# A change to a kernel

A Trainium2 kernel in Tile for eight cores. Each change is traced through the code before it is run; then its result is given, and at the end why.

## The inputs

From the reference program:

~~~python
kernel_name = 'mk_xattn_ffn_d1_seqx_r4_ad5c67'
~~~

The reference program's inputs, by name, type and shape, before any split over the cores:

~~~text
x: bfloat16 [16, 256, 256]
ctx_1024: bfloat16 [16, 256, 256]
L0_xattn_Wq: bfloat16 [256, 256]
L0_xattn_bq: bfloat16 [256]
L0_xattn_Wk: bfloat16 [256, 256]
L0_xattn_bk: bfloat16 [256]
L0_xattn_Wv: bfloat16 [256, 256]
L0_xattn_bv: bfloat16 [256]
L0_xattn_Wo: bfloat16 [256, 256]
L0_xattn_bo: bfloat16 [256]
L0_ffn_clip_x: bfloat16 [1]
L0_ffn_clip_down: bfloat16 [1]
L0_ffn_w_gate: bfloat16 [704, 256]
L0_ffn_w_up: bfloat16 [704, 256]
L0_ffn_w_down: bfloat16 [256, 704]
~~~

## The kernel

This version passes the check below.

~~~python
import contextlib
from concourse import mybir
from concourse.libnrt import ArmIdentity, get_dma_mask_from_physical
BF = mybir.dt.bfloat16
F16 = mybir.dt.float16
F32 = mybir.dt.float32
I16 = mybir.dt.int16
AF = mybir.ActivationFunctionType
ALU = mybir.AluOpType
AX = mybir.AxisListType
EIGHT = ("core_a", "core_b", "hbm")
NARM = 256
def input_shard_spec():
    return {
        "x": (EIGHT, None, None),
        "ctx_1024": (EIGHT, None, None),
        "L0_ffn_w_gate": (EIGHT, None),
        "L0_ffn_w_up": (EIGHT, None),
        "L0_ffn_w_down": (EIGHT, None),
    }
def kernel(tc, ins, outs):
    nc = tc.nc
    V, S, G, T, SY = nc.vector, nc.scalar, nc.gpsimd, nc.tensor, nc.sync
    place = {}
    for k in range(NARM):
        a = ArmIdentity(k, n=NARM)
        place[a.pa.node_id, a.logical] = a.pa
    es = contextlib.ExitStack()
    with es:
        cp = es.enter_context(tc.sbuf_pool(name="cp", bufs=1))
        pp = es.enter_context(tc.psum_pool(name="pp", bufs=2))
        psc = es.enter_context(tc.psum_pool(name="psc", bufs=2))
        pav = es.enter_context(tc.psum_pool(name="pav", bufs=2))
        wp = es.enter_context(tc.sbuf_pool(name="wp", bufs=2))
        ep = es.enter_context(tc.sbuf_pool(name="ep", bufs=5))
        def tile(shape, dt, name):
            return cp.tile(shape, dt, name=name)
        def bank(dt, n):
            return pp.tile([128, n], dt, name="bank", tag="bank")
        wall = [tile([128, 8, 88], BF, f"wall{i}") for i in range(4)]
        wdall = tile([128, 8, 192], BF, "wdall")
        gall = [tile([128, 8, 1], F32, f"gall{i}") for i in range(2)]
        yall = [tile([128, 8, 256], BF, f"yall{i}") for i in range(4)]
        yown = [tile([128, 256], BF, f"yown{i}") for i in range(4)]
        xt = tile([128, 2, 2, 256], BF, "xt")
        ct = tile([128, 2, 2, 256], BF, "ct")
        wk = tile([128, 2, 256], BF, "wk")
        wq = tile([128, 2, 256], BF, "wq")
        wv = tile([128, 2, 256], BF, "wv")
        wo = tile([128, 2, 256], BF, "wo")
        bcb = tile([128, 3, 2], BF, "bcb")
        borow = tile([1, 256], BF, "borow")
        clipb = tile([128, 2], BF, "clipb")
        wg = tile([88, 256], BF, "wg")
        wu = tile([88, 256], BF, "wu")
        wd = tile([32, 704], BF, "wd")
        es.enter_context(tc.manual_schedule())
        xin = ins["x"].rearrange("b (p j) c -> p b j c", j=2)
        cin = ins["ctx_1024"].rearrange("b (p j) c -> p b j c", j=2)
        wr = lambda n: ins["L0_xattn_" + n].rearrange("(o p) c -> p o c", p=128)
        col = lambda n: ins["L0_xattn_" + n].rearrange("(g p) -> p g", p=128)
        SY.dma_start(out=xt[:, 0], in_=xin[:, 0])
        S.dma_start(out=ct[:, 0], in_=cin[:, 0])
        S.dma_start(out=wk[:], in_=wr("Wk"))
        SY.dma_start(out=wq[:], in_=wr("Wq"))
        SY.dma_start(out=wv[:], in_=wr("Wv"))
        S.preload_act_table_set("natural_log_exp_and_others")
        SY.dma_start(out=xt[:, 1], in_=xin[:, 1])
        SY.dma_start(out=ct[:, 1], in_=cin[:, 1])
        ones = tile([128, 128], BF, "ones")
        ident = tile([128, 128], BF, "ident")
        identh = tile([128, 128], F16, "identh")
        identf = tile([128, 128], F32, "identf")
        hmask = tile([128, 2], F32, "hmask")
        epst = tile([128, 1], F32, "epst")
        mhalf = tile([128, 2], F32, "mhalf")
        dum = tile([128, 256], BF, "dum")
        V.memset(ones[:], 1.0)
        G.affine_select(out=ident[:], in_=ones[:], pattern=[[-1, 128]], compare_op=ALU.is_equal, fill=0.0, base=0, channel_multiplier=1)
        G.dma_start(out=bcb[:, 1], in_=col("bk"))
        G.dma_start(out=bcb[:, 0], in_=col("bq"))
        V.memset(epst[:], 1e-5)
        V.memset(mhalf[:], -0.5)
        V.memset(dum[:], 0.0)
        wmx = tile([128, 3, 3], F32, "wmx")
        V.memset(wmx[:], 1.0)
        iv = ident[:].rearrange("p (i r d) -> p i r d", r=2, d=16)
        for r in range(2):
            V.tensor_reduce(out=hmask[:, r:r + 1], in_=iv[:, :, r, :], op=ALU.max, axis=AX.XY)
        va = tile([128, 2, 2, 16, 17], BF, "va")
        V.memset(va[:, :, :, :, 16:17], 1.0)
        V.tensor_copy(out=identh[:], in_=ident[:])
        V.tensor_copy(out=identf[:], in_=ident[:])
        cc = es.enter_context(tc.collective(
            replica_groups=[list(range(8))],
            shared_outs=[w[:] for w in wall] + [wdall[:]] + [g[:] for g in gall] + [y[:] for y in yall], sems=7))
        G.dma_start(out=bcb[:, 2], in_=col("bv"))
        G.dma_start(out=borow[:], in_=ins["L0_xattn_bo"].rearrange("(a c) -> a c", a=1))
        for i, n in enumerate(("clip_x", "clip_down")):
            G.dma_start(out=clipb[:, i:i + 1], in_=ins["L0_ffn_" + n].rearrange("(a c) -> a c", a=1).to_broadcast([128, 1]))
        SY.dma_start(out=wg[:], in_=ins["L0_ffn_w_gate"][:, :])
        SY.dma_start(out=wu[:], in_=ins["L0_ffn_w_up"][:, :])
        SY.dma_start(out=wd[:], in_=ins["L0_ffn_w_down"][:, :])
        SY.dma_start(out=wo[:], in_=wr("Wo"))
        cT = tile([128, 2, 2, 256], BF, "cT")
        xT = tile([128, 2, 4, 128], BF, "xT")
        kz = tile([128, 2, 2, 2, 256], BF, "kz")
        qT = tile([128, 4, 2, 128], BF, "qT")
        xn = tile([128, 4, 256], BF, "xn")
        bcf = tile([128, 3, 2], F32, "bcf")
        bkm = tile([128, 2, 2], F32, "bkm")
        X = lambda t: xt[:, t // 2, t % 2, :]
        st1 = tile([128, 4, 6], F32, "st1")
        mv1 = tile([128, 4, 2], F32, "mv1")
        rs1 = tile([128, 4], F32, "rs1")
        st2 = tile([128, 4, 6], F32, "st2")
        mv2 = tile([128, 4, 2], F32, "mv2")
        rs2 = tile([128, 4], F32, "rs2")
        def stats(src, st, mv, t):
            V.bn_stats(out=st[:, t, :], in_=src)
            V.bn_aggr(out=mv[:, t, :], in_=st[:, t, :])
        def rstd_act(mv, rs, t):
            S.activation(out=rs[:, t:t + 1], in_=mv[:, t, 1:2], func=AF.Ln, bias=epst[:])
            S.activation(out=rs[:, t:t + 1], in_=rs[:, t:t + 1], func=AF.Exp, scale=-0.5)
        def rstd_pool(mv, rs, t):
            G.tensor_scalar(out=rs[:, t:t + 1], in0=mv[:, t, 1:2], scalar1=1e-5, scalar2=None, op0=ALU.add)
            G.tensor_tensor(out=rs[:, t:t + 1], in0=rs[:, t:t + 1], in1=mhalf[:, 0:1], op=ALU.pow)
        def normalise(eng, dst, src, mv, rs, t):
            eng.tensor_scalar(out=dst, in0=src, scalar1=mv[:, t, 0:1], scalar2=rs[:, t:t + 1], op0=ALU.subtract, op1=ALU.mult)
        def transpose_w(w, dst, eng):
            tp = bank(BF, 512)
            v = tp[:].rearrange("p (a o) -> p a o", a=2)
            for a in range(2):
                for o in range(2):
                    T.transpose(v[:, a, o * 128:(o + 1) * 128], w[:, o, a * 128:(a + 1) * 128], ident[:])
            if eng is S:
                S.copy(out=dst[:], in_=v)
            else:
                V.tensor_copy(out=dst[:], in_=v)
        def transpose_ctx(b):
            tp = bank(BF, 512)
            v = tp[:].rearrange("p (a o) -> p a o", a=2)
            for j in range(2):
                for a in range(2):
                    T.transpose(v[:, a, j * 128:(j + 1) * 128], ct[:, b, j, a * 128:(a + 1) * 128], ident[:])
            return v
        def transpose_tok(src, dst, idt, dt, eng=None):
            tp = bank(dt, 256)
            v = tp[:].rearrange("p (a o) -> p a o", a=2)
            for a in range(2):
                T.transpose(v[:, a, :], src[:, a * 128:(a + 1) * 128], idt[:])
            if eng is S:
                S.copy(out=dst, in_=v)
            else:
                V.tensor_copy(out=dst, in_=v)
        def kproj(b, g):
            ps = bank(F32, 256)
            for a in range(2):
                T.matmul(ps[:], lhsT=wkT[:, a, g * 128:(g + 1) * 128], rhs=cT[:, a, b, :], start=(a == 0), stop=(a == 1))
            return ps
        def kevac(ps, b, g, eng):
            for r in range(2):
                if eng is S:
                    S.activation(out=kz[:, b, g, r, :], in_=ps[:], func=AF.Identity, scale=hmask[:, r:r + 1], bias=bkm[:, g, r:r + 1])
                else:
                    V.tensor_scalar(out=kz[:, b, g, r, :], in0=ps[:], scalar1=hmask[:, r:r + 1], scalar2=bkm[:, g, r:r + 1], op0=ALU.mult, op1=ALU.add)
        def qproj(t):
            ps = bank(F32, 256)
            for g in range(2):
                for a in range(2):
                    T.matmul(ps[:, g * 128:(g + 1) * 128], lhsT=wqT[:, a, g * 128:(g + 1) * 128], rhs=xT[:, a, t, :], start=(a == 0), stop=(a == 1))
            for g in range(2):
                V.tensor_scalar(out=qT[:, t, g, :], in0=ps[:, g * 128:(g + 1) * 128], scalar1=bcf[:, 0, g:g + 1], scalar2=None, op0=ALU.add)
        def vproj(b):
            ps = bank(F32, 512)
            for kc in range(2):
                for a in range(2):
                    T.matmul(ps[:, kc * 256:(kc + 1) * 256], lhsT=cT[:, a, b, kc * 128:(kc + 1) * 128], rhs=wvT[:, a, :], start=(a == 0), stop=(a == 1))
            V.tensor_copy(out=va[:, b, :, :, 0:16], in_=ps[:].rearrange("p (k h d) -> p k h d", k=2, h=16))
        sc, et, avt = {}, {}, {}
        def scores(n):
            t, g, hf = n // 4, (n // 2) % 2, n % 2
            b = t // 2
            sc[n] = psc.tile([128, 2, 2, 2, 128], F32, name="sc", tag="sc")
            for kc in range(2):
                for r in range(2):
                    for i in range(2):
                        p0 = 32 * (2 * hf + i)
                        T.matmul(sc[n][:, i, kc, r, :], lhsT=kz[p0:p0 + 32, b, g, r, kc * 128:(kc + 1) * 128], rhs=qT[p0:p0 + 32, t, g, :], start=True, stop=True)
        def expo(n):
            et[n] = ep.tile([128, 2, 2, 2, 128], BF, name="et", tag="et")
            S.activation(out=et[n][:], in_=sc[n][:], func=AF.Exp, scale=0.25)
        def attnv(n):
            t, g, hf = n // 4, (n // 2) % 2, n % 2
            if n % 4 == 0:
                avt[t] = pav.tile([128, 512], F32, name="av", tag="av")
            for i in range(2):
                for r in range(2):
                    h = 8 * g + 4 * hf + 2 * i + r
                    for kc in range(2):
                        T.matmul(avt[t][:, h * 17:(h + 1) * 17], lhsT=et[n][:, i, kc, r, :], rhs=va[:, t // 2, kc, h, :], start=(kc == 0), stop=(kc == 1))
        wkT = tile([128, 2, 256], BF, "wkT")
        wqT = tile([128, 2, 256], BF, "wqT")
        wvT = tile([128, 2, 256], BF, "wvT")
        woT = tile([128, 2, 256], BF, "woT")
        stats(X(0), st1, mv1, 0)
        rstd_act(mv1, rs1, 0)
        v = transpose_ctx(0)
        stats(X(1), st1, mv1, 1)
        transpose_w(wk, wkT, S)
        normalise(V, xn[:, 0], X(0), mv1, rs1, 0)
        V.tensor_copy(out=cT[:, :, 0, :], in_=v)
        for r in range(2):
            V.tensor_copy(out=bcf[:, r], in_=bcb[:, r])
        for r in range(2):
            V.tensor_scalar(out=bkm[:, :, r], in0=bcf[:, 1], scalar1=hmask[:, r:r + 1], scalar2=None, op0=ALU.mult)
        transpose_tok(xn[:, 0], xT[:, :, 0, :], ident, BF)
        transpose_w(wq, wqT, V)
        ps = kproj(0, 0)
        kevac(ps, 0, 0, S)
        rstd_act(mv1, rs1, 1)
        qproj(0)
        scores(0)
        ps = kproj(0, 1)
        scores(1)
        kevac(ps, 0, 1, V)
        normalise(V, xn[:, 1], X(1), mv1, rs1, 1)
        wsrc = [(wg, 88, 256), (wu, 88, 256), (wd, 32, 704)]
        wqi = [tile([p, n], I16, f"wqi{i}") for i, (w, p, n) in enumerate(wsrc)]
        wdq = [tile([p, n], BF, f"wdq{i}") for i, (w, p, n) in enumerate(wsrc)]
        mineW = [tile([128, 88], BF, f"mineW{i}") for i in range(4)]
        mineD = tile([128, 6, 32], BF, "mineD")
        def wmax(i):
            w, p, n = wsrc[i]
            V.tensor_reduce(out=wmx[:p, i, 0:1], in_=w[:], op=ALU.max, axis=AX.X, apply_absolute_value=True)
        def wscale():
            V.tensor_scalar(out=wmx[:, :, 1], in0=wmx[:, :, 0], scalar1=1.0 / 127.0, scalar2=None, op0=ALU.mult)
            V.reciprocal(out=wmx[:, :, 2], in_=wmx[:, :, 1])
        def wquant(i, eng):
            w, p, n = wsrc[i]
            eng.tensor_scalar(out=wqi[i][:], in0=w[:], scalar1=wmx[:p, i, 2:3], scalar2=None, op0=ALU.mult)
            eng.tensor_scalar(out=wdq[i][:], in0=wqi[i][:], scalar1=wmx[:p, i, 1:2], scalar2=None, op0=ALU.mult)
        def wtrans_gu():
            tp = bank(BF, 352)
            for i in range(2):
                for a in range(2):
                    o = (2 * i + a) * 88
                    T.transpose(tp[:, o:o + 88], wdq[i][:, a * 128:(a + 1) * 128], ident[:88, :88])
            for i in range(4):
                V.tensor_copy(out=mineW[i][:], in_=tp[:, i * 88:(i + 1) * 88])
        def wtrans_d():
            tp = bank(BF, 192)
            for k in range(5):
                T.transpose(tp[:, 32 * k:32 * k + 32], wdq[2][:, 128 * k:128 * k + 128], ident[:32, :32])
            for b in range(2):
                T.transpose(tp[64 * b:64 * b + 64, 160:192], wdq[2][:, 640:704], ident[:32, :32])
            V.tensor_copy(out=mineD[:].rearrange("p k h -> p (k h)"), in_=tp[:])
        def wbcast():
            for i in range(4):
                cc.remote_dma_broadcast_einops(wall[i][:], mineW[i][:], remote_sem=cc.sems[0], repeat="R p f -> S p R f")
            cc.remote_dma_broadcast_einops(wdall[:], mineD[:].rearrange("p k h -> p (k h)"), remote_sem=cc.sems[0], repeat="R p f -> S p R f")
            cc.wait_inc(cc.sems[0], 80, acquire=[w[:] for w in wall] + [wdall[:]])
        crow = tile([1, 256], BF, "crow")
        kk = tile([128, 2], F32, "kk")
        def biasrow():
            tp = bank(F32, 256)
            for a in range(2):
                T.matmul(tp[0:1, :], lhsT=bcb[:, 2, a:a + 1], rhs=woT[:, a, :], start=(a == 0), stop=False)
            T.matmul(tp[0:1, :], lhsT=ones[0:1, 0:1], rhs=borow[:], start=False, stop=True)
            V.tensor_copy(out=crow[:], in_=tp[0:1, :])
        def clips():
            S.activation(out=kk[:], in_=clipb[:], func=AF.Exp, scale=-1.0)
            V.tensor_scalar(out=kk[:], in0=kk[:], scalar1=1.0, scalar2=127.0, op0=ALU.add, op1=ALU.mult)
            V.reciprocal(out=kk[:], in_=kk[:])
        x1 = tile([128, 4, 256], F32, "x1")
        xh = tile([128, 4, 256], F16, "xh")
        xhT = tile([128, 2, 4, 128], F16, "xhT")
        am = tile([128, 4], F32, "am")
        ao = tile([128, 4, 256], BF, "ao")
        aT = tile([128, 2, 4, 128], BF, "aT")
        rd = tile([128, 4, 16, 1], F32, "rd")
        wops = {}
        def post_a(t):
            avv = avt[t][:, 0:272].rearrange("p (h d) -> p h d", h=16)
            V.reciprocal(out=rd[:, t], in_=avv[:, :, 16:17])
            V.tensor_tensor(out=ao[:, t, :].rearrange("p (h d) -> p h d", h=16), in0=avv[:, :, 0:16], in1=rd[:, t].to_broadcast([128, 16, 16]), op=ALU.mult)
        def post_b(t, eng=None):
            transpose_tok(ao[:, t], aT[:, :, t, :], ident, BF, eng)
        def post_c(t):
            ps = wops[t] = bank(F32, 256)
            T.matmul(ps[:], lhsT=ones[0:1, :], rhs=crow[:], start=True, stop=False)
            for a in range(2):
                T.matmul(ps[:], lhsT=aT[:, a, t, :], rhs=woT[:, a, :], start=False, stop=(a == 1))
            V.tensor_tensor(out=x1[:, t], in0=ps[:], in1=X(t), op=ALU.add)
            stats(x1[:, t], st2, mv2, t)
        def post_d(t):
            normalise(V, xh[:, t], x1[:, t], mv2, rs2, t)
        def post_e(t):
            V.tensor_reduce(out=am[:, t:t + 1], in_=xh[:, t], op=ALU.max, axis=AX.X, apply_absolute_value=True)
        def post_f(t, eng=None):
            transpose_tok(xh[:, t], xhT[:, :, t, :], identh, F16, eng)
        def ctx1():
            vv = transpose_ctx(1)
            V.tensor_copy(out=cT[:, :, 1, :], in_=vv)
        def kp1(g):
            kevac(kproj(1, g), 1, g, V)
        plan = {
            0: [lambda: transpose_tok(xn[:, 1], xT[:, :, 1, :], ident, BF), lambda: transpose_w(wv, wvT, V)],
            1: [lambda: qproj(1), lambda: vproj(0)],
            2: [lambda: stats(X(2), st1, mv1, 2), lambda: stats(X(3), st1, mv1, 3),
                lambda: rstd_pool(mv1, rs1, 2), lambda: rstd_pool(mv1, rs1, 3), ctx1],
            3: [lambda: normalise(V, xn[:, 2], X(2), mv1, rs1, 2), lambda: kp1(0), lambda: normalise(G, xn[:, 3], X(3), mv1, rs1, 3)],
            4: [lambda: transpose_tok(xn[:, 2], xT[:, :, 2, :], ident, BF), lambda: wmax(0), lambda: qproj(2)],
            5: [lambda: wmax(1), lambda: transpose_w(wo, woT, V)],
            6: [lambda: post_a(0), lambda: kp1(1), biasrow],
            7: [lambda: post_b(0), lambda: wmax(2), wscale, lambda: wquant(0, G), lambda: wquant(1, V), lambda: wquant(2, V)],
            8: [lambda: post_c(0), lambda: rstd_pool(mv2, rs2, 0), lambda: vproj(1)],
            9: [lambda: transpose_tok(xn[:, 3], xT[:, :, 3, :], ident, BF), lambda: post_d(0), lambda: qproj(3)],
            10: [lambda: post_a(1), lambda: post_f(0), lambda: post_e(0), wtrans_gu],
            11: [lambda: post_b(1), wtrans_d, wbcast],
            12: [lambda: post_c(1), lambda: rstd_pool(mv2, rs2, 1), clips],
            13: [lambda: post_d(1), lambda: post_f(1), lambda: post_e(1)],
            14: [lambda: post_a(2), lambda: post_b(2)],
            15: [lambda: post_c(2), lambda: rstd_act(mv2, rs2, 2)],
        }
        for n in range(16):
            expo(n)
            if n >= 2:
                attnv(n - 2)
            for f in plan[n]:
                f()
            if n + 2 < 16:
                scores(n + 2)
        dm = psc.tile([128, 2, 512], F32, name="dm", tag="sc")
        def warm(k):
            for _ in range(k):
                T.matmul(dm[:, 0, 0:256], lhsT=dum[:, 0:128], rhs=dum[:], start=True, stop=True)
        attnv(14)
        post_d(2)
        attnv(15)
        post_a(3)
        post_f(2, S)
        warm(2)
        post_b(3)
        post_e(2)
        warm(3)
        post_c(3)
        rstd_act(mv2, rs2, 3)
        warm(6)
        post_d(3)
        post_f(3, S)
        post_e(3)
        def global_max(colsrc, ncol, i, nm, nw):
            c1 = wp.tile([128, 1], F32, name="c1" + nm)
            V.tensor_reduce(out=c1[:], in_=colsrc, op=ALU.max, axis=AX.X)
            tp = bank(F32, 128)
            T.matmul(tp[:], lhsT=c1[:].to_broadcast([128, 128]), rhs=identf[:], start=True, stop=True)
            warm(nw)
            m1 = wp.tile([128, 1], F32, name="m1" + nm)
            V.tensor_reduce(out=m1[:], in_=tp[:], op=ALU.max, axis=AX.X)
            cc.remote_dma_broadcast_einops(gall[i][:], m1[:], remote_sem=cc.sems[1 + i], repeat="R p f -> S p R f")
            cc.wait_inc(cc.sems[1 + i], 16, acquire=[gall[i][:]])
            s_ = wp.tile([128, 3], F32, name="s_" + nm)
            V.tensor_reduce(out=s_[:, 0:1], in_=gall[i][:, :, 0], op=ALU.max, axis=AX.X)
            V.tensor_scalar(out=s_[:, 1:2], in0=s_[:, 0:1], scalar1=kk[:, i:i + 1], scalar2=None, op0=ALU.mult)
            V.reciprocal(out=s_[:, 2:3], in_=s_[:, 1:2])
            return s_
        s1 = global_max(am[:], 4, 0, "x", 12)
        S.preload_act_table_set("silu_and_others")
        xi = tile([128, 2, 512], I16, "xi")
        xq = tile([128, 2, 512], BF, "xq")
        for a in range(2):
            V.tensor_scalar(out=xi[:, a, :], in0=xhT[:, a].rearrange("p t q -> p (t q)"), scalar1=s1[:, 2:3], scalar2=None, op0=ALU.mult)
            V.tensor_scalar(out=xq[:, a, :], in0=xi[:, a, :], scalar1=127.0, scalar2=-128.0, op0=ALU.min, op1=ALU.max)
        hT = tile([128, 5, 512], BF, "hT")
        hT5 = tile([128, 256], BF, "hT5")
        hm = tile([128, 6], F32, "hm")
        gw = [w[:].rearrange("p r f -> p (r f)") for w in wall]
        pgs, sgs, ubs = {}, {}, {}
        def up_mm(k):
            pg = pgs[k] = psc.tile([128, 2, 512], F32, name="pg", tag="sc")
            for u in range(2):
                for a in range(2):
                    w = gw[2 * u + a]
                    if k < 5:
                        T.matmul(pg[:, u, :], lhsT=w[:, 128 * k:128 * k + 128], rhs=xq[:, a, :], start=(a == 0), stop=(a == 1))
                    else:
                        for b in range(2):
                            T.matmul(pg[64 * b:64 * b + 64, u, 0:256], lhsT=w[:, 640:704], rhs=xq[:, a, 256 * b:256 * b + 256], start=(a == 0), stop=(a == 1))
        def up_act(k, both):
            n = 512 if k < 5 else 256
            sg = sgs[k] = wp.tile([128, 512], BF, name="sg", tag="sg")
            S.activation(out=sg[:, 0:n], in_=pgs[k][:, 0, 0:n], func=AF.Silu, scale=s1[:, 1:2])
            if both:
                ubs[k] = wp.tile([128, 512], BF, name="ub", tag="ub")
                S.copy(out=ubs[k][:], in_=pgs[k][:, 1, :])
        def up_vec(k):
            if k == 5:
                V.tensor_tensor(out=hT5[:], in0=pgs[k][:, 1, 0:256], in1=sgs[k][:, 0:256], op=ALU.mult)
                V.tensor_reduce(out=hm[:, 5:6], in_=hT5[:], op=ALU.max, axis=AX.X, apply_absolute_value=True)
            else:
                u = ubs[k][:] if k in ubs else pgs[k][:, 1, :]
                V.tensor_tensor(out=hT[:, k, :], in0=u, in1=sgs[k][:], op=ALU.mult)
                V.tensor_reduce(out=hm[:, k:k + 1], in_=hT[:, k, :], op=ALU.max, axis=AX.X, apply_absolute_value=True)
        for k in range(6):
            up_mm(k)
            up_act(k, k in (1, 2, 3, 4))
            up_vec(k)
        s2 = global_max(hm[:], 6, 1, "h", 12)
        sy = wp.tile([128, 1], F32, name="sy")
        V.tensor_scalar(out=sy[:], in0=s2[:, 1:2], scalar1=s1[:, 1:2], scalar2=None, op0=ALU.mult)
        hi = tile([128, 6, 512], I16, "hi")
        hq = tile([128, 6, 512], BF, "hq")
        wdn = wdall[:].rearrange("p r (k h) -> p r k h", k=6)
        o = outs[0].rearrange("(r b) (p j) c -> p r b j c", r=8, j=2)
        for t in range(4):
            sl = slice(t * 128, (t + 1) * 128)
            b = t // 2
            s5 = slice((t % 2) * 128, (t % 2) * 128 + 128)
            p5 = slice(64 * b, 64 * b + 64)
            V.tensor_scalar(out=hi[:, 0:5, sl], in0=hT[:, :, sl], scalar1=s2[:, 2:3], scalar2=None, op0=ALU.mult)
            V.tensor_scalar(out=hi[p5, 5, sl], in0=hT5[p5, s5], scalar1=s2[p5, 2:3], scalar2=None, op0=ALU.mult)
            V.tensor_scalar(out=hq[:, 0:5, sl], in0=hi[:, 0:5, sl], scalar1=127.0, scalar2=-128.0, op0=ALU.min, op1=ALU.max)
            V.tensor_scalar(out=hq[p5, 5, sl], in0=hi[p5, 5, sl], scalar1=127.0, scalar2=-128.0, op0=ALU.min, op1=ALU.max)
            ps = bank(F32, 256)
            for k in range(6):
                r = slice(0, 128) if k < 5 else p5
                T.matmul(ps[:], lhsT=hq[r, k, sl], rhs=wdn[r, :, k, :], start=(k == 0), stop=(k == 5))
            V.scalar_tensor_tensor(out=yown[t][:], in0=ps[:], scalar=sy[:], in1=x1[:, t], op0=ALU.mult, op1=ALU.add)
        for arm in tc.SwitchCoreId([mybir.EngineType.Pool], n=NARM):
            rank = arm.logical % 8
            base = arm.logical - rank
            at = lambda r: place[arm.pa.node_id, base + r]
            mask = lambda r: get_dma_mask_from_physical(at(r).phys % 128, at(0).phys % 128)
            if rank:
                for t in range(4):
                    cc.remote_dma(yall[t][:, rank, :], yown[t][:], remote_sem=cc.sems[3 + t],
                                  pid=at(0).pnc, routing_id=at(0).rid, dma_engine_mask=mask(rank))
            else:
                cc.wait_entry_barrier(synchronizes=[])
                total = sum(bin(mask(r)).count("1") for r in range(1, 8))
                for t in range(4):
                    cc.wait_inc(cc.sems[3 + t], total, acquire=[yall[t][:]])
        pid_sp = SY.partition_id()
        pid_act = S.partition_id()
        ov = lambda t: o[:, :, t // 2, t % 2, :]
        def own(t):
            SY.dma_start(out=ov(t)[:, 0], in_=yown[t][:], cond=(pid_sp == 0))
        def far(t):
            SY.dma_start(out=ov(t)[:, 1:4], in_=yall[t][:, 1:4], cond=(pid_sp == 0))
            S.dma_start(out=ov(t)[:, 4:8], in_=yall[t][:, 4:8], cond=(pid_act == 0))
        own(0)
        own(1)
        far(0)
        own(2)
        far(1)
        own(3)
        far(2)
        far(3)
~~~

## The check

Each version is built for the chip and then run in the instruction-level simulator with its race detector on. The run must end, and the outputs must be finite and agree with the reference within bounds. A version can fail by a data race, a semaphore race, a deadlock, NaN or inf, wrong values, a read of memory that it has not written, or a refusal by the build. The simulator fills memory that was never written with NaN and refuses most reads of bytes that still belong to an earlier tile. Tile gives a tile its slot at its first write; tiles of one tag take their slots in the order in which the code first writes them, while other ready work may be reordered; a deadlock over slots is found when the kernel is built.

## Change 1, to the kernel above

~~~diff
--- before.py
+++ after.py
@@ -28,11 +28,11 @@
     es = contextlib.ExitStack()
     with es:
         cp = es.enter_context(tc.sbuf_pool(name="cp", bufs=1))
-        pp = es.enter_context(tc.psum_pool(name="pp", bufs=2))
+        pp = es.enter_context(tc.psum_pool(name="pp", bufs=4))
         psc = es.enter_context(tc.psum_pool(name="psc", bufs=2))
         pav = es.enter_context(tc.psum_pool(name="pav", bufs=2))
         wp = es.enter_context(tc.sbuf_pool(name="wp", bufs=2))
-        ep = es.enter_context(tc.sbuf_pool(name="ep", bufs=5))
+        ep = es.enter_context(tc.sbuf_pool(name="ep", bufs=6))
         def tile(shape, dt, name):
             return cp.tile(shape, dt, name=name)
         def bank(dt, n):
@@ -61,7 +61,7 @@
         col = lambda n: ins["L0_xattn_" + n].rearrange("(g p) -> p g", p=128)
         SY.dma_start(out=xt[:, 0], in_=xin[:, 0])
         S.dma_start(out=ct[:, 0], in_=cin[:, 0])
-        S.dma_start(out=wk[:], in_=wr("Wk"))
+        SY.dma_start(out=wk[:], in_=wr("Wk"))
         SY.dma_start(out=wq[:], in_=wr("Wq"))
         SY.dma_start(out=wv[:], in_=wr("Wv"))
         S.preload_act_table_set("natural_log_exp_and_others")
@@ -172,11 +172,11 @@
             for g in range(2):
                 V.tensor_scalar(out=qT[:, t, g, :], in0=ps[:, g * 128:(g + 1) * 128], scalar1=bcf[:, 0, g:g + 1], scalar2=None, op0=ALU.add)
         def vproj(b):
-            ps = bank(F32, 512)
             for kc in range(2):
+                ps = bank(F32, 256)
                 for a in range(2):
-                    T.matmul(ps[:, kc * 256:(kc + 1) * 256], lhsT=cT[:, a, b, kc * 128:(kc + 1) * 128], rhs=wvT[:, a, :], start=(a == 0), stop=(a == 1))
-            V.tensor_copy(out=va[:, b, :, :, 0:16], in_=ps[:].rearrange("p (k h d) -> p k h d", k=2, h=16))
+                    T.matmul(ps[:], lhsT=cT[:, a, b, kc * 128:(kc + 1) * 128], rhs=wvT[:, a, :], start=(a == 0), stop=(a == 1))
+                V.tensor_copy(out=va[:, b, kc, :, 0:16], in_=ps[:].rearrange("p (h d) -> p h d", h=16))
         sc, et, avt = {}, {}, {}
         def scores(n):
             t, g, hf = n // 4, (n // 2) % 2, n % 2
@@ -210,12 +210,12 @@
         transpose_w(wk, wkT, S)
         normalise(V, xn[:, 0], X(0), mv1, rs1, 0)
         V.tensor_copy(out=cT[:, :, 0, :], in_=v)
+        transpose_tok(xn[:, 0], xT[:, :, 0, :], ident, BF)
+        transpose_w(wq, wqT, V)
         for r in range(2):
             V.tensor_copy(out=bcf[:, r], in_=bcb[:, r])
         for r in range(2):
             V.tensor_scalar(out=bkm[:, :, r], in0=bcf[:, 1], scalar1=hmask[:, r:r + 1], scalar2=None, op0=ALU.mult)
-        transpose_tok(xn[:, 0], xT[:, :, 0, :], ident, BF)
-        transpose_w(wq, wqT, V)
         ps = kproj(0, 0)
         kevac(ps, 0, 0, S)
         rstd_act(mv1, rs1, 1)
@@ -262,6 +262,7 @@
             cc.wait_inc(cc.sems[0], 80, acquire=[w[:] for w in wall] + [wdall[:]])
         crow = tile([1, 256], BF, "crow")
         kk = tile([128, 2], F32, "kk")
+        ik = tile([128, 2], F32, "ik")
         def biasrow():
             tp = bank(F32, 256)
             for a in range(2):
@@ -270,10 +271,12 @@
             V.tensor_copy(out=crow[:], in_=tp[0:1, :])
         def clips():
             S.activation(out=kk[:], in_=clipb[:], func=AF.Exp, scale=-1.0)
-            V.tensor_scalar(out=kk[:], in0=kk[:], scalar1=1.0, scalar2=127.0, op0=ALU.add, op1=ALU.mult)
-            V.reciprocal(out=kk[:], in_=kk[:])
+            V.tensor_scalar(out=ik[:], in0=kk[:], scalar1=1.0, scalar2=127.0, op0=ALU.add, op1=ALU.mult)
+            V.reciprocal(out=kk[:], in_=ik[:])
         x1 = tile([128, 4, 256], F32, "x1")
-        xh = tile([128, 4, 256], F16, "xh")
+        xhs = tile([128, 3, 256], F16, "xh")
+        xh3 = tile([128, 257], F16, "xh3")
+        xh = lambda t: xhs[:, t] if t < 3 else xh3[:, 0:256]
         xhT = tile([128, 2, 4, 128], F16, "xhT")
         am = tile([128, 4], F32, "am")
         ao = tile([128, 4, 256], BF, "ao")
@@ -294,139 +297,171 @@
             V.tensor_tensor(out=x1[:, t], in0=ps[:], in1=X(t), op=ALU.add)
             stats(x1[:, t], st2, mv2, t)
         def post_d(t):
-            normalise(V, xh[:, t], x1[:, t], mv2, rs2, t)
+            normalise(V, xh(t), x1[:, t], mv2, rs2, t)
         def post_e(t):
-            V.tensor_reduce(out=am[:, t:t + 1], in_=xh[:, t], op=ALU.max, axis=AX.X, apply_absolute_value=True)
+            V.tensor_reduce(out=am[:, t:t + 1], in_=xh(t), op=ALU.max, axis=AX.X, apply_absolute_value=True)
         def post_f(t, eng=None):
-            transpose_tok(xh[:, t], xhT[:, :, t, :], identh, F16, eng)
+            transpose_tok(xh(t), xhT[:, :, t, :], identh, F16, eng)
         def ctx1():
             vv = transpose_ctx(1)
             V.tensor_copy(out=cT[:, :, 1, :], in_=vv)
         def kp1(g):
             kevac(kproj(1, g), 1, g, V)
+        def rstd_pool23():
+            G.tensor_scalar(out=rs1[:, 2:4], in0=mv1[:, 2:4, 1], scalar1=1e-5, scalar2=None, op0=ALU.add)
+            G.tensor_tensor(out=rs1[:, 2:4], in0=rs1[:, 2:4], in1=mhalf[:], op=ALU.pow)
+        def xtr(t):
+            transpose_tok(xn[:, t], xT[:, :, t, :], ident, BF)
         plan = {
-            0: [lambda: transpose_tok(xn[:, 1], xT[:, :, 1, :], ident, BF), lambda: transpose_w(wv, wvT, V)],
+            0: [lambda: xtr(1), lambda: transpose_w(wv, wvT, V)],
             1: [lambda: qproj(1), lambda: vproj(0)],
-            2: [lambda: stats(X(2), st1, mv1, 2), lambda: stats(X(3), st1, mv1, 3),
-                lambda: rstd_pool(mv1, rs1, 2), lambda: rstd_pool(mv1, rs1, 3), ctx1],
-            3: [lambda: normalise(V, xn[:, 2], X(2), mv1, rs1, 2), lambda: kp1(0), lambda: normalise(G, xn[:, 3], X(3), mv1, rs1, 3)],
-            4: [lambda: transpose_tok(xn[:, 2], xT[:, :, 2, :], ident, BF), lambda: wmax(0), lambda: qproj(2)],
-            5: [lambda: wmax(1), lambda: transpose_w(wo, woT, V)],
-            6: [lambda: post_a(0), lambda: kp1(1), biasrow],
-            7: [lambda: post_b(0), lambda: wmax(2), wscale, lambda: wquant(0, G), lambda: wquant(1, V), lambda: wquant(2, V)],
+            2: [lambda: stats(X(2), st1, mv1, 2), lambda: stats(X(3), st1, mv1, 3), rstd_pool23, ctx1],
+            3: [lambda: wmax(0), lambda: kp1(0), lambda: normalise(V, xn[:, 2], X(2), mv1, rs1, 2), lambda: normalise(G, xn[:, 3], X(3), mv1, rs1, 3)],
+            4: [lambda: xtr(2), lambda: wmax(1), lambda: transpose_w(wo, woT, V)],
+            5: [lambda: qproj(2), lambda: wmax(2), wscale, lambda: wquant(0, G), lambda: wquant(1, G)],
+            6: [lambda: post_a(0), lambda: kp1(1)],
+            7: [lambda: post_b(0), biasrow, lambda: xtr(3), lambda: wquant(2, V)],
             8: [lambda: post_c(0), lambda: rstd_pool(mv2, rs2, 0), lambda: vproj(1)],
-            9: [lambda: transpose_tok(xn[:, 3], xT[:, :, 3, :], ident, BF), lambda: post_d(0), lambda: qproj(3)],
-            10: [lambda: post_a(1), lambda: post_f(0), lambda: post_e(0), wtrans_gu],
-            11: [lambda: post_b(1), wtrans_d, wbcast],
-            12: [lambda: post_c(1), lambda: rstd_pool(mv2, rs2, 1), clips],
-            13: [lambda: post_d(1), lambda: post_f(1), lambda: post_e(1)],
-            14: [lambda: post_a(2), lambda: post_b(2)],
-            15: [lambda: post_c(2), lambda: rstd_act(mv2, rs2, 2)],
+            9: [lambda: qproj(3), wtrans_gu],
+            10: [lambda: post_a(1), lambda: post_d(0), wtrans_d, wbcast],
+            11: [lambda: post_b(1), lambda: post_f(0)],
+            12: [lambda: post_c(1), lambda: rstd_pool(mv2, rs2, 1), lambda: post_e(0), clips],
+            13: [lambda: warm(2)],
+            14: [lambda: post_a(2), lambda: post_d(1), lambda: warm(2)],
+            15: [lambda: post_b(2), lambda: post_f(1), lambda: post_e(1)],
         }
+        avs = {3: [0], 4: [1], 5: [2, 3]}
+        dum_t = [None]
+        def warm(k):
+            if k and dum_t[0] is None:
+                dum_t[0] = bank(F32, 256)
+            for _ in range(k):
+                T.matmul(dum_t[0][:], lhsT=dum[:, 0:128], rhs=dum[:], start=True, stop=True)
         for n in range(16):
             expo(n)
-            if n >= 2:
-                attnv(n - 2)
+            for m in avs.get(n, [n - 2] if n > 5 else []):
+                attnv(m)
             for f in plan[n]:
                 f()
             if n + 2 < 16:
                 scores(n + 2)
-        dm = psc.tile([128, 2, 512], F32, name="dm", tag="sc")
-        def warm(k):
-            for _ in range(k):
-                T.matmul(dm[:, 0, 0:256], lhsT=dum[:, 0:128], rhs=dum[:], start=True, stop=True)
         attnv(14)
+        post_c(2)
+        attnv(15)
+        rstd_pool(mv2, rs2, 2)
+        post_a(3)
+        warm(4)
+        post_b(3)
         post_d(2)
-        attnv(15)
-        post_a(3)
+        warm(2)
+        post_c(3)
         post_f(2, S)
-        warm(2)
-        post_b(3)
+        rstd_act(mv2, rs2, 3)
         post_e(2)
-        warm(3)
-        post_c(3)
-        rstd_act(mv2, rs2, 3)
-        warm(6)
+        V.tensor_reduce(out=xh3[:, 256:257], in_=am[:, 0:3], op=ALU.max, axis=AX.X)
+        warm(8)
         post_d(3)
         post_f(3, S)
-        post_e(3)
-        def global_max(colsrc, ncol, i, nm, nw):
-            c1 = wp.tile([128, 1], F32, name="c1" + nm)
-            V.tensor_reduce(out=c1[:], in_=colsrc, op=ALU.max, axis=AX.X)
+        c1 = tile([128, 1], F32, "c1x")
+        V.tensor_reduce(out=c1[:], in_=xh3[:], op=ALU.max, axis=AX.X, apply_absolute_value=True)
+        def global_max(c1, i, nm, nw):
             tp = bank(F32, 128)
             T.matmul(tp[:], lhsT=c1[:].to_broadcast([128, 128]), rhs=identf[:], start=True, stop=True)
+            dum_t[0] = None
             warm(nw)
+            dum_t[0] = None
             m1 = wp.tile([128, 1], F32, name="m1" + nm)
             V.tensor_reduce(out=m1[:], in_=tp[:], op=ALU.max, axis=AX.X)
             cc.remote_dma_broadcast_einops(gall[i][:], m1[:], remote_sem=cc.sems[1 + i], repeat="R p f -> S p R f")
             cc.wait_inc(cc.sems[1 + i], 16, acquire=[gall[i][:]])
             s_ = wp.tile([128, 3], F32, name="s_" + nm)
             V.tensor_reduce(out=s_[:, 0:1], in_=gall[i][:, :, 0], op=ALU.max, axis=AX.X)
-            V.tensor_scalar(out=s_[:, 1:2], in0=s_[:, 0:1], scalar1=kk[:, i:i + 1], scalar2=None, op0=ALU.mult)
-            V.reciprocal(out=s_[:, 2:3], in_=s_[:, 1:2])
+            V.reciprocal(out=s_[:, 2:3], in_=s_[:, 0:1])
             return s_
-        s1 = global_max(am[:], 4, 0, "x", 12)
+        s1 = global_max(c1, 0, "x", 14)
         S.preload_act_table_set("silu_and_others")
         xi = tile([128, 2, 512], I16, "xi")
         xq = tile([128, 2, 512], BF, "xq")
         for a in range(2):
-            V.tensor_scalar(out=xi[:, a, :], in0=xhT[:, a].rearrange("p t q -> p (t q)"), scalar1=s1[:, 2:3], scalar2=None, op0=ALU.mult)
+            V.tensor_scalar(out=xi[:, a, :], in0=xhT[:, a].rearrange("p t q -> p (t q)"), scalar1=s1[:, 2:3], scalar2=ik[:, 0:1], op0=ALU.mult, op1=ALU.mult)
+        for a in range(2):
             V.tensor_scalar(out=xq[:, a, :], in0=xi[:, a, :], scalar1=127.0, scalar2=-128.0, op0=ALU.min, op1=ALU.max)
-        hT = tile([128, 5, 512], BF, "hT")
-        hT5 = tile([128, 256], BF, "hT5")
-        hm = tile([128, 6], F32, "hm")
+        V.tensor_scalar(out=s1[:, 1:2], in0=s1[:, 0:1], scalar1=kk[:, 0:1], scalar2=None, op0=ALU.mult)
+        hT = tile([128, 6, 512], BF, "hT")
+        hx = tile([128, 261], BF, "hx")
         gw = [w[:].rearrange("p r f -> p (r f)") for w in wall]
+        V.memset(hT[0:64, 5, 256:512], 0.0)
         pgs, sgs, ubs = {}, {}, {}
         def up_mm(k):
-            pg = pgs[k] = psc.tile([128, 2, 512], F32, name="pg", tag="sc")
+            if k % 3 == 2:
+                pg = pgs[k] = [pav.tile([128, 512], F32, name="av", tag="av")[:] for _ in range(2)]
+            else:
+                pgt = psc.tile([128, 2, 512], F32, name="pg", tag="sc")
+                pg = pgs[k] = [pgt[:, 0, :], pgt[:, 1, :]]
             for u in range(2):
                 for a in range(2):
                     w = gw[2 * u + a]
                     if k < 5:
-                        T.matmul(pg[:, u, :], lhsT=w[:, 128 * k:128 * k + 128], rhs=xq[:, a, :], start=(a == 0), stop=(a == 1))
-                    else:
-                        for b in range(2):
-                            T.matmul(pg[64 * b:64 * b + 64, u, 0:256], lhsT=w[:, 640:704], rhs=xq[:, a, 256 * b:256 * b + 256], start=(a == 0), stop=(a == 1))
+                        T.matmul(pg[u], lhsT=w[:, 128 * k:128 * k + 128], rhs=xq[:, a, :], start=(a == 0), stop=(a == 1))
+                if k == 5:
+                    for b in range(2):
+                        for a in range(2):
+                            T.matmul(pg[u][64 * b:64 * b + 64, 0:256], lhsT=gw[2 * u + a][:, 640:704], rhs=xq[:, a, 256 * b:256 * b + 256], start=(a == 0), stop=(a == 1))
         def up_act(k, both):
             n = 512 if k < 5 else 256
-            sg = sgs[k] = wp.tile([128, 512], BF, name="sg", tag="sg")
-            S.activation(out=sg[:, 0:n], in_=pgs[k][:, 0, 0:n], func=AF.Silu, scale=s1[:, 1:2])
+            sg = sgs[k] = wp.tile([128, 512], BF, name="sg", tag="sg", bufs=3)
+            S.activation(out=sg[:, 0:n], in_=pgs[k][0][:, 0:n], func=AF.Silu, scale=s1[:, 1:2])
             if both:
-                ubs[k] = wp.tile([128, 512], BF, name="ub", tag="ub")
-                S.copy(out=ubs[k][:], in_=pgs[k][:, 1, :])
+                ubs[k] = wp.tile([128, 512], BF, name="ub", tag="ub", bufs=3)
+                S.copy(out=ubs[k][:], in_=pgs[k][1])
         def up_vec(k):
             if k == 5:
-                V.tensor_tensor(out=hT5[:], in0=pgs[k][:, 1, 0:256], in1=sgs[k][:, 0:256], op=ALU.mult)
-                V.tensor_reduce(out=hm[:, 5:6], in_=hT5[:], op=ALU.max, axis=AX.X, apply_absolute_value=True)
+                V.tensor_tensor(out=hx[:, 0:256], in0=pgs[k][1][:, 0:256], in1=sgs[k][:, 0:256], op=ALU.mult)
             else:
-                u = ubs[k][:] if k in ubs else pgs[k][:, 1, :]
+                u = ubs[k][:] if k in ubs else pgs[k][1]
                 V.tensor_tensor(out=hT[:, k, :], in0=u, in1=sgs[k][:], op=ALU.mult)
-                V.tensor_reduce(out=hm[:, k:k + 1], in_=hT[:, k, :], op=ALU.max, axis=AX.X, apply_absolute_value=True)
+        def up_max(k):
+            V.tensor_reduce(out=hx[:, 256 + k:257 + k], in_=hT[:, k, :], op=ALU.max, axis=AX.X, apply_absolute_value=True)
         for k in range(6):
             up_mm(k)
             up_act(k, k in (1, 2, 3, 4))
             up_vec(k)
-        s2 = global_max(hm[:], 6, 1, "h", 12)
+            if k:
+                up_max(k - 1)
+        c2 = tile([128, 1], F32, "c1h")
+        V.tensor_reduce(out=c2[:], in_=hx[:], op=ALU.max, axis=AX.X, apply_absolute_value=True)
+        V.tensor_copy(out=hT[:, 5, 0:256], in_=hx[:, 0:256])
+        V.tensor_copy(out=hT[64:128, 5, 256:512], in_=hx[64:128, 0:256])
+        s2 = global_max(c2, 1, "h", 14)
         sy = wp.tile([128, 1], F32, name="sy")
-        V.tensor_scalar(out=sy[:], in0=s2[:, 1:2], scalar1=s1[:, 1:2], scalar2=None, op0=ALU.mult)
         hi = tile([128, 6, 512], I16, "hi")
         hq = tile([128, 6, 512], BF, "hq")
         wdn = wdall[:].rearrange("p r (k h) -> p r k h", k=6)
         o = outs[0].rearrange("(r b) (p j) c -> p r b j c", r=8, j=2)
-        for t in range(4):
+        def down_q(t):
             sl = slice(t * 128, (t + 1) * 128)
-            b = t // 2
-            s5 = slice((t % 2) * 128, (t % 2) * 128 + 128)
-            p5 = slice(64 * b, 64 * b + 64)
-            V.tensor_scalar(out=hi[:, 0:5, sl], in0=hT[:, :, sl], scalar1=s2[:, 2:3], scalar2=None, op0=ALU.mult)
-            V.tensor_scalar(out=hi[p5, 5, sl], in0=hT5[p5, s5], scalar1=s2[p5, 2:3], scalar2=None, op0=ALU.mult)
-            V.tensor_scalar(out=hq[:, 0:5, sl], in0=hi[:, 0:5, sl], scalar1=127.0, scalar2=-128.0, op0=ALU.min, op1=ALU.max)
-            V.tensor_scalar(out=hq[p5, 5, sl], in0=hi[p5, 5, sl], scalar1=127.0, scalar2=-128.0, op0=ALU.min, op1=ALU.max)
+            V.tensor_scalar(out=hi[:, :, sl], in0=hT[:, :, sl], scalar1=s2[:, 2:3], scalar2=ik[:, 1:2], op0=ALU.mult, op1=ALU.mult)
+            if t == 0:
+                V.tensor_scalar(out=sy[:], in0=s2[:, 0:1], scalar1=kk[:, 1:2], scalar2=s1[:, 1:2], op0=ALU.mult, op1=ALU.mult)
+            V.tensor_scalar(out=hq[:, :, sl], in0=hi[:, :, sl], scalar1=127.0, scalar2=-128.0, op0=ALU.min, op1=ALU.max)
+        def down_mm(t):
+            sl = slice(t * 128, (t + 1) * 128)
+            p5 = slice(64 * (t // 2), 64 * (t // 2) + 64)
             ps = bank(F32, 256)
             for k in range(6):
                 r = slice(0, 128) if k < 5 else p5
                 T.matmul(ps[:], lhsT=hq[r, k, sl], rhs=wdn[r, :, k, :], start=(k == 0), stop=(k == 5))
+            return ps
+        def down_y(t, ps):
             V.scalar_tensor_tensor(out=yown[t][:], in0=ps[:], scalar=sy[:], in1=x1[:, t], op0=ALU.mult, op1=ALU.add)
+        down_q(0)
+        p_ = down_mm(0)
+        for t in range(4):
+            if t < 3:
+                down_q(t + 1)
+            down_y(t, p_)
+            if t < 3:
+                p_ = down_mm(t + 1)
         for arm in tc.SwitchCoreId([mybir.EngineType.Pool], n=NARM):
             rank = arm.logical % 8
             base = arm.logical - rank
~~~

### Trace

1. The hunks in order.
- `pp` goes from 2 to 4 bufs and `ep` from 5 to 6.
- The `wk` load moves to the SY queue.
- `vproj` is split into two tiles of 256 fp32.
- The `bcf`/`bkm` casts move behind two transposes.
- `ik` is a new tile.
- `xh` becomes `xhs` (3 tokens) plus `xh3` with 257 columns.
- `rstd_pool23` and `xtr` are added, and the plan and `avs` are reordered.
- `warm` moves to tag `bank` through `dum_t`.
- The tail is reordered, and `global_max` takes a ready column.
- `hT` gets six blocks and `hx` 261 columns; `hT5` and `hm` go.
- `up_mm` uses tag `av` for k=2 and 5; `sg` and `ub` get three slots.
- The down loop is pipelined.

2. Do four `bank` slots fit PSUM? A `psc` tile is 2·2·2·128·4 = 4096 B, so two take 8 KiB. `pav` takes two of 2048 B, 4 KiB. That leaves 4 KiB of 16. The largest `bank` requests are now `bank(BF, 512)` = 1024 B and `bank(F32, 256)` = 1024 B; the only 2048 B one was `vproj`'s, now split. Four times 1024 B is 4096 B, and the bytes total exactly 16 KiB. If each tile were rounded up to 2 KiB, the total would be 8+4+8 = 20 KiB and the build would refuse. The printed lines do not show the pool's rounding, so this stays the main open risk.

3. If two half-bank tiles share a bank, can a `start=True` harm the neighbour? The Trainium skill's PSUM page says such a matmul clears the bits of the whole bank, not data, and only an open group suffers. Each group in `kproj`, `qproj`, `vproj`, `post_c`, `biasrow` and `down_mm` is issued contiguously, and that skill's TensorE page keeps matmuls in program order. No group is open when another begins. A Vector read beside a PE write in the other half must be ordered per bank; bank-level dependencies are generated, though whether they span two tiles is not printed.

4. Can `dum_t` starve the tag? It is first written at n=13 and last used in `warm(8)`. In between come `post_b(2)`, `post_f(1)`, `post_c(2)`, `post_b(3)`, `post_c(3)` and `post_f(2)`, each evacuated at once. Slots come from a free pool, so three remain for a sequence that needs one or two. `dum_t[0] = None` then gives a fresh tile after `tp`. No cycle appears.

5. The start. `transpose_ctx(0)` holds one slot, `transpose_w(wk)` a second, and the copy to `cT` frees the first. The `bcf` and `bkm` writes still precede `kevac(ps, 0, 0, S)` and `qproj(0)`. `wk` is still loaded before its transpose, by a tracked DMA.

6. The plan's producers.
- `qproj(1)` at n=1 precedes `scores(4)` at n=2.
- For `scores(8)` at n=6: `xn[:,2]` normalised at 3, `xtr(2)` at 4, `qproj(2)` at 5, `kp1(0)` at 3.
- `scores(10)` at n=8 needs `kp1(1)`, issued at 6.
- `scores(12)` at n=10 needs `qproj(3)` at 9 and `xtr(3)` at 7.
- `woT` at 4 precedes `biasrow` at 7, which precedes `post_c(0)` at 8.

7. The attention lag. `avs` runs 0 at n=3, 1 at 4, 2 and 3 at 5; n=6 takes 4, and n=15 takes 13. Then 14 and 15 follow the loop, so none is missed. `et` holds at most four live tiles against six slots. `vproj(0)` at 1 precedes `attnv(0)`, and `vproj(1)` at 8 precedes `attnv(8)` at 10. `post_a(0)` at 6 follows `attnv(3)`. `avt[2]` at 10 takes the slot freed by `post_a(0)`, and `avt[3]` at 14 the one freed by `post_a(1)` at 10.

8. Weights. `wmax` runs at 3, 4 and 5, and then `wscale`, so all three maxima exist before the first `wquant`. `wquant(0, G)` and `wquant(1, G)` precede `wtrans_gu` at 9; `wquant(2, V)` at 7 precedes `wtrans_d` at 10. GpSimd touches SBUF only. The broadcast still makes five sends before the wait for 80.

9. Are all 257 columns of `xh3` written? `post_d(3)` fills 0:256. Column 256 takes the maximum of `am[:, 0:3]`, whose entries come from `post_e(0)` at 12, `post_e(1)` at 15 and `post_e(2)` just before. Each is a maximum of F16 values, so storing it as F16 loses nothing, and max accumulates no sum. `rstd_pool(mv2, rs2, 2)` precedes `post_d(2)`, and `rstd_act(mv2, rs2, 3)` precedes `post_d(3)`.

10. Scaling. `ik` = 127(1+e^-c) and `kk` = 1/ik. Old: 1/(max·kk). New: `s1[:, 2:3]` times `ik`, the same value. `s1[:, 1:2]` = max·kk is written before `up_act` reads it. `sy` is s2max·kk·s1[1], written in `down_q(0)` before `down_y(0)`. Paired pointer scalars are both F32, so they share a dtype, as the skill's VectorE page requires.

11. The up phase. k=0, 1, 3 and 4 use `sc`, where scores have been consumed; k=2 and 5 take two `av` tiles each. k=2 waits for `avt[2]` and `avt[3]`, both read by `post_a`; k=5 waits for k=2's Silu and copy. For k=5 the b loop is now outside a, so each group is contiguous on its own 64 partitions. `up_vec` takes at most one PSUM operand.

12. `hx` and `hT`. Columns 256..260 come from `up_max(0)`..`up_max(4)`, issued at k=1..5, and 0:256 from `up_vec(5)`. Block 5 of `hT`: columns 0:256 are copied on all partitions, 256:512 on 64:128, and the memset fills 0:64, so `down_q` reads nothing unwritten. For t=2, p5 = 64:128 reads columns 256:384, which hold `hx[64:128, 0:128]`: b=1's tokens, as before.

13. The down loop. `p_` of t is read by `down_y(t, p_)` before `down_mm(t + 1)` replaces it, and `down_q(t + 1)` precedes that matmul. `yown[0..3]` are all written before the sends; send counts and waits are unchanged.

14. SBUF grows by about 2 KiB for `et`, 2 KiB for `sg`/`ub` and 1 KiB for `hT`, plus small tiles. Growth is small.

15. Weighing. Dataflow, values and slot order close throughout. The riskiest new access is a `bank` tile beside another in one PSUM bank. The split of `vproj` into `bank(F32, 256)` brings every request to at most 1024 B, which closes the byte count at 16 KiB exactly. Per-tile rounding to a bank would instead give a refusal by the build. The forecast is a pass, with that refusal as the chief alternative.

Verdict before the run: it passes the check (chance of passing: 62 in 100).

### Result

The version was refused by the build.

~~~text
ValueError: Not enough space for pool "pav" with 4 kb per partition, max_allocated=0 in MemoryType.PSUM. There was 0 banks left
Pool allocated at kernel.py:39
~~~

## Trying a fix

Step 2 named this refusal: with whole-bank rounding, `pp` at `bufs=4` and `psc` take all eight banks, hence "0 banks left" for `pav`'s "4 kb". `pp` must return to two slots; a fresh tile per `warm` call stops `dum_t` pinning one of them.

~~~diff
--- before.py
+++ after.py
@@ -29,5 +29,5 @@
     with es:
         cp = es.enter_context(tc.sbuf_pool(name="cp", bufs=1))
-        pp = es.enter_context(tc.psum_pool(name="pp", bufs=4))
+        pp = es.enter_context(tc.psum_pool(name="pp", bufs=2))
         psc = es.enter_context(tc.psum_pool(name="psc", bufs=2))
         pav = es.enter_context(tc.psum_pool(name="pav", bufs=2))
@@ -334,5 +334,5 @@
         dum_t = [None]
         def warm(k):
-            if k and dum_t[0] is None:
+            if k:
                 dum_t[0] = bank(F32, 256)
             for _ in range(k):
~~~

The pools now need 2 + 4 + 2 = 8 banks, exactly what PSUM has. Two `bank` slots suffice: at most one evacuated tile is live when another is first written, as with `v` beside the `wk` transposes or `tp` beside `warm`. Each warm tile ends with its own call, so no later tile waits on a later use of it. What remains is a second fault elsewhere in the long change that the refusal hid. Chance of passing: 82 in 100.

The patched version passed the check.

The pass confirms that the pools fit and that nothing in the patched version fails the check; it was not run on a chip. The patch cures the fault and gives up the four `bank` slots. "`pp` must return to two slots" holds only while `psc` and `pav` keep theirs. Cutting two 1024 B halves from one whole-bank tile is another way to find room for more `bank` buffers. The `warm` hunk was not tested alone, so its need is unproven.

## Why change 1 failed

The deciding rule is Tile's: a PSUM slot is padded to whole banks, so it costs at least 2 KiB however small its tile. The eight banks of a partition come from the Trainium skill's PSUM page. Before the change, `bufs=2` on each of the three pools filled PSUM exactly. Halving `vproj`'s tile to `bank(F32, 256)` saved bytes inside a slot, but no bank.

On a chip. The build refuses this version, so no program exists and nothing reaches a chip.

The trace in hindsight. Step 2 computed the refusal and then set it aside because "the printed lines do not show the pool's rounding". The pools before the change already used the whole budget once rounded, which left no room for two more slots.

Step 15 repeated the error: the 1024 B requests do close "the byte count at 16 KiB exactly", but whole banks decide, not the bytes requested.

Step 3 asked about "two half-bank tiles" sharing a bank. Separate live tiles never do, because of the same padding, so the question did not arise, and what step 15 calls "the riskiest new access" cannot occur.

Step 10 says "the same value" of the new scaling. That holds in exact arithmetic only: the order of the reciprocal and the products changed, so the fp32 rounding can differ. The patched version keeps this scaling and stayed within the bounds of the check.

Step 4's slot argument rested on four slots that do not fit beside the other two pools. The first run stopped at allocation, so nothing was simulated. The patched version keeps the rest of the change and passed, so no second fault for this check was hidden there. It tells nothing about one `dum_t` tile held across calls with two slots, since the patch removed that too.

To carry over. When a change raises `bufs` of a PSUM pool, round each tag's largest tile up to whole 2 KiB banks, multiply by its slots, and compare the sum over all open PSUM pools with 8. Shrinking a tile that already fits one bank frees nothing.
